# A change to a kernel

A Trainium2 kernel in raw Bass. Each change is traced through the code before it is run; then its result is given, and at the end why.

## The inputs

The reference program's inputs, by name, type and shape:

~~~text
x: float32 [128, 32, 512]
cond_128: float32 [128, 128]
fside_S_0: float32 [32]
L0_cond_W0: float32 [128, 128]
L0_cond_b0: float32 [128]
L0_cond_W1: float32 [128, 128]
L0_cond_b1: float32 [128]
L0_cond_W2: float32 [128, 8]
L0_cond_b2: float32 [8]
L0_cond_weight: float32 [8, 32, 32, 1]
L0_cond_bias_k: float32 [8, 32]
L0_ffn_A: float32 [4, 16, 512]
L0_ffn_B: float32 [4, 512, 16]
L0_ffn_Wr: float32 [4, 512]
L1_cond_weight: float32 [32, 8, 9]
L1_cond_c_weight: float32 [32, 128]
L1_ffn_w_gate: float32 [1376, 512]
L1_ffn_w_up: float32 [1376, 512]
L1_ffn_w_down: float32 [512, 1376]
~~~

## The kernel

This version passes the check below. Parts that the changes do not touch are left out, as marked.

~~~python
from contextlib import ExitStack
import numpy as np
import concourse.bass as bass
from concourse import mybir
ALU = mybir.AluOpType
ACT = mybir.ActivationFunctionType
AX = mybir.AxisListType
F32 = mybir.dt.float32
F16 = mybir.dt.float16
I32 = mybir.dt.int32
U16 = mybir.dt.uint16
RMAX = bass.bass_isa.ReduceOp.max
ds = bass.ds
P = 128
BATCH, CHAN, H = 128, 32, 512
TOK = BATCH * CHAN
TILES = TOK // P
BPT = P // CHAN
GT = 8
GROUPS = TILES // GT
SUP = 4
KTAP, PAD = 9, 4
KUP = 64.0
KT = H // P
EXP_N, TOPK, RANK, MIX_K = 4, 2, 16, 8
ER = EXP_N * RANK
AWN = ER + EXP_N
SCALE = 16.0 / 4.0
INNER = 1376
MT = -(-INNER // P)
INNER_P = MT * P
LAST = INNER - (MT - 1) * P
NC = 512
CHUNKS = TOK // NC
HALF = TOK // 2
BLK = 32
# ... lines 37 to 41 left out
WUP = 1024.0
VDN = 1.0 / 16.0
SIG_ONE = 65536.0
def constants():
# ... lines 46 to 50 left out
    before = np.broadcast_to((j < e).astype(np.float32).reshape(1, -1), (P, EXP_N * EXP_N))
    after = np.broadcast_to((j > e).astype(np.float32).reshape(1, -1), (P, EXP_N * EXP_N))
# ... lines 53 to 59 left out
def pick1(ap, i):
    if isinstance(i, int):
        return ap[:, i]
    one = ap[:, ds(i, 1)]
    return one.rearrange("p a b -> p (a b)") if len(one.shape) == 3 else one.rearrange("p a b c -> p (a b) c")
class Chain:
    def __init__(self, eng, sem):
        self.eng, self.sem, self.base, self.n = eng, sem, 0, 0
# ... lines 68 to 73 left out
    def then(self, ins):
        self(ins)
        self.settle()
# ... lines 77 to 79 left out
    def iteration(self, start, i, per):
        self.base, self.n = start + i * per, 0
    def end(self, start, count, per):
        assert self.n == per, (self.n, per)
        self.base, self.n = start + count * per, 0
def build(nc, a, out):
    with ExitStack() as ctx:
# ... lines 87 to 92 left out
        KB = 1024
        WT = 8 * INNER_P * 2
        O_A, O_B, O_WG, O_WU = 0, 64 * KB, 128 * KB, 128 * KB + WT
# ... lines 96 to 109 left out
        wgT = at(O_WG, [8, INNER_P], F16)
        wuT = at(O_WU, [8, INNER_P], F16)
        wdT = view(wd_region, 0, [MT, 2, H], F16)
        wdT8 = view(wd_region, 0, [MT, 8, P], F16)
        xT = at(O_B, [8, TOK], F16)
# ... lines 115 to 180 left out
        prep_a, prep_b = prep_buffers(wd_region, 0), prep_buffers(arena, O_A + 48 * KB)
# ... lines 182 to 186 left out
        gbuf = at(O_A, [2, TOK], F32)
        ubuf = at(O_A, [2, TOK], F32)
# ... lines 189 to 192 left out
        nv = at(O_WG, [2, HALF], F32)
# ... lines 194 to 221 left out
        gS = sb("gS", [P, MT], F32)
        uS = sb("uS", [P, MT], F32)
# ... lines 224 to 233 left out
        vm = sb("vm", [P, 4], F32)
        vmq = sb("vmq", [P, 2], U16)
        st2 = sb("st2", [P, 2], F32)
        ident = cst[:, C_ID:C_ID + P]
        bank = [ctx.enter_context(nc.psum_tensor(f"bank{i}", [P, 512], F32)) for i in range(8)]
        X, G, S, U, O = range(5)
        SC, INV, ZP, NSC, NINV = 0, 1, 2, 3, 4
        def par(which, col):
            return rg[:, which, col:col + 1]
# ... lines 243 to 273 left out
        s_x1o = sem("x1_stored")
        s_cv = sem("conv_done")
        s_cve = sem("conv_evacuated")
# ... lines 277 to 288 left out
        s_par = sem("range_known")
        s_vm = sem("largest_gate")
        s_vma = sem("largest_gate_act")
        xq_q = sem("x_quantised")
        xq_v = sem("x_integer")
        xq_hi = sem("x_high")
        xq_lo = sem("x_low")
        xq_t = sem("x_turned")
        xq_ed = sem("x_turned_copied_dve")
        xq_ea = sem("x_turned_copied_act")
        g_mm = sem("gate_mm")
        g_ev = sem("gate_evacuated")
        g_st = [sem(f"gate_stored{i}") for i in range(2)]
        g_rd = sem("gate_reduced")
        u_mm = sem("up_mm")
        u_ev = sem("up_evacuated")
        u_st = [sem(f"up_stored{i}") for i in range(2)]
        u_rd = sem("up_reduced")
# ... lines 307 to 311 left out
        s_pr = sem("gated_ready")
        s_pst = [sem(f"gated_stored{i}") for i in range(2)]
# ... lines 314 to 323 left out
        s_dmm = sem("down_mm")
        s_dev = sem("down_evacuated")
        s_x1i = [sem(f"x1_loaded{i}") for i in range(2)]
        s_out = [sem(f"out_stored{i}") for i in range(2)]
        N_SMALL = 15
        N_SLOT = ((MT + 1) // 2, MT // 2)
# ... lines 330 to 335 stand in the diff
            eng.sem_inc(s_none, 1)
        block = ctx.enter_context(nc.Block())
        @block.sync
        def _(sp):
            def small(dst, src):
                sp.dma_start(dst, src).then_inc(s_load, 16)
# ... lines 342 to 364 left out
            with sp.Fori(0, GROUPS - 1) as g:
                sp.wait_ge(s_y0, (g + 1) * GT)
                sp.dma_start(xin, x_v[:, ds((g + 1) * GT, GT), :]).then_inc(s_xin, 16)
                sp.wait_ge(s_x1, (g + 1) * GT + 2)
                sp.dma_start(rows[:, ds(g * GT, GT), :], xres).then_inc(s_x1o, 16)
                sp.wait_ge(s_lo0, g * 2 + 2)
                sp.wait_ge(s_x1o, g * 16 + 16)
                sp.dma_start(xres, x_v[:, ds((g + 1) * GT, GT), :]).then_inc(s_xres, 16)
                for s in range(2):
                    settle_wait(sp, (wn_used[s], g + 2))
                    sp.dma_start(wn[:, s], wg_v[ds(g * 2 * P + (2 + s) * P, P), :]).then_inc(wn_in[s], 16)
            sp.wait_ge(s_x1, GROUPS * GT + 2)
            sp.dma_start(rows[:, (GROUPS - 1) * GT:, :], xres).then_inc(s_x1o, 16)
# ... lines 378 to 384 left out
            sp.wait_ge(xq_q, CHUNKS)
            for s in range(2):
                sp.sem_inc(g_st[s], 16)
            def load_units(m):
                settle_wait(sp, (wn_used[0], m + U0 + 1))
                sp.dma_start(wn[:, 0], wu_v[ds(m * P, P), :]).then_inc(wn_in[0], 16)
                settle_wait(sp, (wn_used[1], m + U1 + 1))
                sp.dma_start(wn3[:, 1], wd_v[:, :, ds(m * P, P)]).then_inc(wn_in[1], 16)
            def load_last_units():
                sp.wait_ge(wn_used[0], MT - 1 + U0 + 1)
                sp.dma_start(wn[0:LAST, 0], wu_v[(MT - 1) * P:INNER, :]).then_inc(wn_in[0], 16)
                sp.wait_ge(wn_used[1], MT - 1 + U1 + 1)
                sp.dma_start(wn3[:, 1, :, 0:LAST], wd_v[:, :, (MT - 1) * P:INNER]).then_inc(wn_in[1], 16)
            gd_v, ud_v, sd_v, od_v = (t.rearrange("m p t -> p m t") for t in (gd, ud, sd, od))
            def store_gate(m, slot):
# ... lines 400 to 438 stand in the diff
            sp.wait_ge(s_pst[1], 16 + 16 * MT)
            sp.wait_ge(u_rd, 2 + MT)
            sp.sem_inc(s_pos[0], 16)
            sp.sem_inc(s_pos[1], 16)
            def load_factors(m, half):
                sp.dma_start(pin[:, half], pick1(sd_v, m)[:, half * HALF:(half + 1) * HALF])\
                    .then_inc(s_pin[half], 16)
                sp.dma_start(uin[:, half], pick1(ud_v, m)[:, half * HALF:(half + 1) * HALF])\
# ... lines 447 to 464 left out
            def load_chunk(c, slot):
                src = od_v[:, :, c * NC:(c + 1) * NC] if isinstance(c, int) else od_v[:, :, ds(c * NC, NC)]
                sp.dma_start(pd[:, slot].rearrange("p (m t) -> p m t", m=MT), src).then_inc(s_din[slot], 16)
# ... lines 468 to 476 left out
            sp.wait_ge(s_par, 5)
            sp.sem_inc(s_out[0], 16)
            sp.sem_inc(s_out[1], 16)
# ... lines 480 to 490 left out
            for s in range(2):
                sp.wait_ge(s_out[s], 16 + 16 * (CHUNKS // 2))
        @block.vector
        def _(dve):
# ... lines 495 to 501 left out
            ch(V.memset(wbd.rearrange("p a b c -> p (a b c)"), 0.0))
            ch(V.memset(st2[:, :], -3.0e38))
            V.memset(ones[:, :], 1.0).then_inc(s_zero, 1)
            ch.settle()
            dve.sem_inc(s_zero, 1)
            for s in range(2):
# ... lines 508 to 514 stand in the diff
            dve.sem_inc(s_sq, 1)
            dve.sem_inc(s_v2, 4)
            dve.sem_inc(s_dv, 1)
            dve.sem_inc(s_dev, 4)
            dve.wait_ge(s_load, 16 * N_SMALL)
            V.tensor_copy(id16[:, :], ident).then_inc(s_ev, 1)
# ... lines 521 to 523 left out
            V.tensor_copy(awT.rearrange("p a b -> p (a b)"), bank[1][:, 0:KT * AWN]).then_inc(s_ev, 1)
# ... lines 525 to 531 left out
            V.tensor_reduce(smx[:, 0:1], bank[7][:, 0:MIX_K], AX.X, ALU.max, negate=True).then_inc(s_ev, 1)
# ... lines 533 to 549 left out
            def power_of_two(dst, src):
                V_i = src.bitcast(I32)
                ch.then(V.tensor_scalar(dst.bitcast(I32), V_i, 0x7F800000, None, ALU.bitwise_and))
            dve.wait_ge(s_wdn, 16)
            ch.then(V.tensor_reduce(dR[:, :], wdnat, AX.X, ALU.max, apply_absolute_value=True))
            ch.then(V.tensor_scalar(dR[:, :], dR[:, :], 1.0 / WMAX, TINY, ALU.mult, ALU.max))
            power_of_two(dS[:, :], dR[:, :])
# ... lines 557 to 563 stand in the diff
                blocks = [NB, BLK]
                def b(v):
                    return v.unsqueeze(2).broadcast_to([P] + blocks)
                dve.wait_ge(wn_in[slot], (u + 1) * 16)
                ch.then(V.tensor_reduce(wsc[:, 0], w.rearrange("p (b k) -> p b k", k=BLK), AX.X, ALU.max,
                                        apply_absolute_value=True))
                ch.then(V.tensor_scalar(wsc[:, 1], wsc[:, 0], 1.0 / WMAX, TINY, ALU.mult, ALU.max))
                ch.then(V.reciprocal(wsc[:, 2], wsc[:, 1]))
                last = V.tensor_tensor(wi.rearrange("p (b k) -> p b k", k=BLK),
                                       w.rearrange("p (b k) -> p b k", k=BLK), b(wsc[:, 2]), ALU.mult)
                if clear:
                    ch.then(last)
                    pad = wn[LAST:P, 0] if slot == 0 else wn[:, 1].rearrange("p (t i) -> p t i", t=KT)[:, :, LAST:P]
                    last = V.memset(pad, 0.0)
                last.then_inc(wn_used[slot], 1)
                dve.wait_ge(wn_used[slot], u + 2)
                ch(V.tensor_scalar(wi, wi, MAGIC, MAGIC, ALU.add, ALU.subtract))
# ... lines 581 to 587 stand in the diff
                    ch.then(V.tensor_tensor(wsc[:, 3].rearrange("p (t b) -> p t b", t=KT),
                                            wsc[:, 1].rearrange("p (t b) -> p t b", t=KT),
                                            dR[:, :].unsqueeze(2).broadcast_to([P, KT, NB // KT]), ALU.mult))
                ch.then(V.tensor_tensor(wi.rearrange("p (b k) -> p b k", k=BLK),
                                        wi.rearrange("p (b k) -> p b k", k=BLK), b(wsc[:, 3]), ALU.mult))
                dve.wait_ge(hl_turned[slot], u + 1)
                ch.then(V.tensor_copy(wsp[:, slot, 0:H], wi))
                V.tensor_tensor(wsp[:, slot, H:2 * H], wi, wsp[:, slot, 0:H], ALU.subtract)\
                    .then_inc(hl_ready[slot], 1)
            dve.wait_ge(s_wk, 16 * 16)
            for half in range(2):
                for j in range(BPT):
                    r = slice(CHAN * j, CHAN * (j + 1))
                    src = wk[r].rearrange("p o k -> p k o")
# ... lines 602 to 618 left out
            Z_STEPS, G_STEPS = 2, 12
# ... lines 620 to 649 left out
            def add_delta(g):
# ... lines 651 to 654 left out
                for s in range(2):
                    settle_wait(dve, (s_hi0, g * 2 + s + 1))
                    ts = slice(s * SUP, (s + 1) * SUP)
                    V.tensor_tensor(xl0[:, ts, PAD:PAD + H], xres[:, ts], xh0[:, ts, PAD:PAD + H], ALU.subtract)\
                        .then_inc(s_lo0, 1)
            def y_range(g, s):
                dve.wait_ge(s_cve, g * GT + s * SUP + SUP + 2)
                at_ = g * GT + s * SUP
                v = y1[:, at_:at_ + SUP] if isinstance(g, int) else y1[:, ds(at_, SUP)]
                col = slice(g * 2 + s, g * 2 + s + 1) if isinstance(g, int) else ds(g * 2 + s, 1)
# ... lines 665 to 671 left out
            PER = Z_STEPS + G_STEPS + 4 + 2 * PREP_G
# ... lines 673 to 687 left out
            def known_range(which, n, k=None):
# ... lines 689 to 693 left out
                dve.sem_inc(s_st, 1)
# ... lines 695 to 706 left out
                ch.then(V.tensor_scalar(par(which, ZP), par(which, ZP), MAGIC, None, ALU.subtract))
                if k is not None:
                    ch.then(V.tensor_scalar(par(which, INV), par(which, INV), k, None, ALU.mult))
                ch.then(V.tensor_scalar(par(which, NSC), par(which, SC), -1.0, None, ALU.mult))
                ch.then(V.tensor_scalar(par(which, NINV), par(which, INV), -1.0, None, ALU.mult))
            known_range(X, 2 * GROUPS)
            dve.sem_inc(s_par, 1)
            ch.then(V.tensor_scalar(gS[:, :], gS[:, :], par(X, SC), 1.0 / (WUP * VDN), ALU.mult, ALU.mult))
# ... lines 715 to 769 stand in the diff
            V.tensor_scalar(vm[:, 0:1], vmq[:, 0:1], -1.0, par(G, ZP), ALU.mult, ALU.add).then_inc(s_vm, 1)
            dve.wait_ge(s_vma, 2)
            ch.then(V.tensor_scalar(vmq[:, 1:2], vm[:, 1:2], SIG_ONE, None, ALU.mult))
            ch.then(V.tensor_tensor(vm[:, 2:3], vm[:, 0:1], vmq[:, 1:2], ALU.mult))
            ch.then(V.tensor_scalar(st[:, S, 0:1], vm[:, 2:3], -1.0, None, ALU.mult))
            def gated(m, half):
                n = m * 2 + half
                dve.wait_ge(s_gq, n + 1)
                dve.wait_ge(s_pst[half], m * 16 + 16)
                V.tensor_scalar(nv[:, half], gq, -1.0, par(G, ZP), ALU.mult, ALU.add).then_inc(s_nv, 1)
                dve.wait_ge(s_sig, n + 1)
                V.tensor_scalar(sq, sig, SIG_ONE, None, ALU.mult).then_inc(s_sq, 1)
# ... lines 782 to 798 stand in the diff
            known_range(S, 0, k=vm[:, 3:4])
            dve.wait_ge(u_rd, 2 + MT)
            known_range(U, MT)
            dve.sem_inc(s_par, 2)
            def product(m, half):
                n = m * 2 + half
                dve.wait_ge(s_q2, n * 2 + 1)
                V.tensor_scalar(vg, qg[:, half], par(S, ZP), None, ALU.subtract).then_inc(s_v2, 1)
                dve.wait_ge(s_q2, n * 2 + 2)
                V.tensor_scalar(vu, qu[:, half], par(U, ZP), None, ALU.subtract).then_inc(s_v2, 1)
                settle_wait(dve, (s_v2, n * 2 + 2 + 4), (s_pos[half], m * 16 + 16))
                col = slice(n, n + 1) if isinstance(n, int) else ds(n, 1)
                V.tensor_tensor_reduce(prod[:, half], vg, vu, 1.0, st2[:, 1:2], ALU.mult, ALU.max,
                                       st2[:, 1:2]).then_inc(s_po, 1)
                dve.wait_ge(s_po, n + 1)
                ch(V.tensor_reduce(st_lo[:, col], prod[:, half], AX.X, ALU.min))
# ... lines 815 to 824 left out
            dve.sem_inc(s_par, 1)
            def d_integer(c, s):
                dve.wait_ge(s_dq, c + 1)
                dve.wait_ge(s_dhi, c + 1)
                V.tensor_scalar(vd, qd, par(O, ZP), VDN, ALU.subtract, ALU.mult).then_inc(s_dv, 1)
# ... lines 830 to 839 left out
            def d_room(pair, s):
                dve.wait_ge(s_x1i[s], pair * 16 + 16)
                dve.wait_ge(s_out[s], pair * 16 + 16)
            dve.wait_ge(s_par, 5)
            d_integer(0, 0)
            for t in range(KT):
                ch.then(V.tensor_scalar(dgS[:, :], ident, dS[:, t:t + 1], None, ALU.mult))
                dve.sem_inc(s_dg, 1)
# ... lines 848 to 856 left out
            for s in range(2):
                d_room((CHUNKS - 2) // 2, s)
                d_out(CHUNKS - 2 + s, s)
        @block.scalar
        def _(act):
            A = nc.scalar
            act.wait_ge(s_zero, 2)
            for j in range(BPT):
                for g in range(4):
                    r = 8 * g
# ... lines 867 to 873 stand in the diff
            act.sem_inc(u_ev, 4)
            act.sem_inc(s_dhi, 1)
            for s in range(2):
                act.sem_inc(wt_copied[s], 1)
            act.wait_ge(s_pe, PE_AT["h1"])
            A.activation(h1T, bank[5][:, 0:P], ACT.Gelu, bias=b01[:, 0:1]).then_inc(s_act, 1)
            act.wait_ge(s_pe, PE_AT["h2"])
            A.activation(h2T, bank[6][:, 0:P], ACT.Gelu, bias=b01[:, 1:2]).then_inc(s_act, 1)
# ... lines 882 to 884 left out
            def copy_weights(u, slot, dst):
                settle_wait(act, (hl_turned[slot], u + 2))
                A.activation(dst, bank[4 + slot][:, :].bitcast(F16).rearrange("p (a b) -> p a b", a=8), ACT.Copy)\
                    .then_inc(wt_copied[slot], 1)
            def y0_out(g):
                for t in range(GT):
# ... lines 891 to 893 left out
                    A.activation(y0T[:, t % 2], bank[t % 2][:, :], ACT.Copy).then_inc(s_y0e, 1)
            def gates_exp(g):
                act.wait_ge(s_d4, g + 1)
                A.activation(gate_t[:, 5, 0:GT * EXP_N], gate_t[:, 4, 0:GT * EXP_N], ACT.Exp).then_inc(s_exp, 1)
            def gmid_out(g):
                for h in range(2):
                    act.wait_ge(s_gt, g * 2 + h + 1)
                    A.activation(gmidT[0:ER, h * SUP:(h + 1) * SUP].rearrange("p a b -> p (a b)"),
                                 bank[4 + h][0:ER, :], ACT.Copy).then_inc(s_gte, 1)
            def x1_high(g):
                for s in range(2):
                    act.wait_ge(s_x1, g * GT + s * SUP + SUP + 2)
                    ts = slice(s * SUP, (s + 1) * SUP)
                    A.activation(xh0[:, ts, PAD:PAD + H], xres[:, ts], ACT.Copy).then_inc(s_hi0, 1)
            def conv_out(g, t):
                settle_wait(act, (s_cv, g * GT + t + 1))
                tile = g * GT + t
                bias = ctxcol[:, tile:tile + 1] if isinstance(g, int) else ctxcol[:, ds(tile, 1)]
                A.activation(pick1(y1, tile), bank[t % 2][:, :], ACT.Identity, bias=bias, scale=1.0 / KUP)\
                    .then_inc(s_cve, 1)
# ... lines 914 to 932 left out
            def x_quant(c):
                settle_wait(act, (xq_v, c + 1))
                v = y1[:, c * SUP:(c + 1) * SUP] if isinstance(c, int) else y1[:, ds(c * SUP, SUP)]
                A.activation(xq, v.rearrange("p a b -> p (a b)"), ACT.Identity, bias=par(X, ZP), scale=par(X, INV))\
                    .then_inc(xq_q, 1)
            def x_high(c, s):
                act.wait_ge(xq_v, c + 2)
# ... lines 940 to 964 stand in the diff
                    act.wait_ge(rd, m + 1)
                settle_wait(act, (mm, m * CHUNKS + c + 1))
# ... lines 967 to 991 stand in the diff
                act.wait_ge(s_nv, n + 1)
                A.activation(gq, graw[:, half], ACT.Identity, bias=par(G, ZP), scale=par(G, INV)).then_inc(s_gq, 1)
            def gate_sigmoid(m, half):
                n = m * 2 + half
                act.wait_ge(s_nv, n + 2)
                act.wait_ge(s_sq, n + 1)
                A.activation(sig, nv[:, half], ACT.Sigmoid, scale=par(G, NSC)).then_inc(s_sig, 1)
            def up_step(pair, slot):
# ... lines 1000 to 1015 stand in the diff
                    act.wait_ge(s_pin[half], m * 32 + 32)
                    act.wait_ge(s_v2, m * 4 + half * 2 + 2)
                    A.activation(qg[:, half], pin[:, half], ACT.Identity, bias=par(S, ZP), scale=par(S, NINV))\
                        .then_inc(s_q2, 1)
                    A.activation(qu[:, half], uin[:, half], ACT.Identity, bias=par(U, ZP), scale=par(U, INV))\
                        .then_inc(s_q2, 1)
            act.wait_ge(s_par, 5)
            with act.Fori(0, CHUNKS // 2) as i:
                for s in range(2):
# ... lines 1025 to 1027 left out
                    A.activation(qd, pd[:, s], ACT.Identity, bias=par(O, ZP), scale=par(O, INV)).then_inc(s_dq, 1)
                    act.wait_ge(s_dv, c + 2)
                    act.wait_ge(s_dmm, c * SUP + SUP)
                    A.activation(hd[:, s, 0:CH], vd, ACT.Copy).then_inc(s_dhi, 1)
        @block.gpsimd
        def _(pool):
            G_ = nc.gpsimd
            pc = Chain(pool, pch)
            def load(dst, src, signal):
                pool.dma_start(dst, src).then_inc(signal, 16)
# ... lines 1038 to 1075 left out
        def _(pe):
            T = nc.tensor
            for s in range(2):
                pe.sem_inc(hl_turned[s], 1)
            pe.sem_inc(xq_t, 2 * SUP)
            pe.sem_inc(s_dmm, 2 * SUP)
# ... lines 1082 to 1086 left out
            T.transpose(bank[0][:, 0:P], cond, ident).then_inc(s_pe, 1)
            for t in range(KT):
                last = T.transpose(bank[1][:, t * AWN:(t + 1) * AWN], aw[0:AWN, t * P:(t + 1) * P],
                                   cst[0:AWN, C_ID:C_ID + AWN])
            last.then_inc(s_pe, 1)
            for t in range(4):
                last = T.transpose(bank[2][0:ER, t * P:(t + 1) * P], bnat[:, t], ident)
            last.then_inc(s_pe, 1)
            for t in range(2):
                last = T.transpose(bank[3][:, t * P:(t + 1) * P], mixnat[:, t], ident)
            last.then_inc(s_pe, 1)
            T.transpose(bank[4][:, 0:CHAN], cw[0:CHAN, :], cst[0:CHAN, C_ID:C_ID + CHAN]).then_inc(s_pe, 1)
            pe.wait_ge(s_ev, EV_AT["condT"])
            T.matmul(bank[5][:, 0:P], w0, condT, start=True, stop=True).then_inc(s_pe, 1)
# ... lines 1101 to 1109 left out
            for b in range(BPT):
                last = T.matmul(bank[1][CHAN * b:CHAN * (b + 1), 0:TILES], biask[0:MIX_K, :], attT_v[:, b],
                                start=True, stop=True)
            last.then_inc(s_pe, 1)
            condT_v = condT.rearrange("d (t b) -> d b t", b=BPT)
            for b in range(BPT):
                last = T.matmul(bank[2][CHAN * b:CHAN * (b + 1), 0:TILES], cwT, condT_v[:, b], start=True, stop=True)
            last.then_inc(s_pe, 1)
# ... lines 1118 to 1120 left out
            for t in range(KT):
                last = T.matmul(bank[4][:, 0:AWN], ones[:, :], awT[:, t], start=(t == 0), stop=(t == KT - 1))
            last.then_inc(s_pe, 1)
            def turn(wsp, u, slot):
                pe.wait_ge(hl_ready[slot], u + 1)
                pe.wait_ge(wt_copied[slot], u + 1)
                for b in range(8):
                    last = T.transpose(b16(4 + slot)[:, b * P:(b + 1) * P], wsp[:, slot, b * P:(b + 1) * P], id16[:, :])
                last.then_inc(hl_turned[slot], 1)
            pe.wait_ge(s_ev, EV_AT["sumaw"])
            def y0(g, t):
                pe.wait_ge(s_y0e, g * GT + t + 1)
                for k in range(KT):
                    last = T.matmul(bank[t % 2][:, k * P:(k + 1) * P], xin[:, t, k * P:(k + 1) * P], mixbd[:, t],
                                    start=True, stop=True)
                last.then_inc(s_y0, 1)
            def z(g, t):
                pe.wait_ge(s_y0e, g * GT + t + 3)
                for k in range(KT):
                    last = T.matmul(bank[2 + t // SUP][:, (t % SUP) * AWN:(t % SUP + 1) * AWN],
                                    y0T[:, t % 2, k * P:(k + 1) * P], awT[:, k], start=(k == 0), stop=(k == KT - 1))
                last.then_inc(s_z1, 1)
            def mixed(g):
                pe.wait_ge(s_bd, g * BPT + BPT)
                pe.wait_ge(s_xin, g * 16 + 16)
                if not isinstance(g, int):
                    pe.wait_ge(s_cve, (g - 1) * GT + 2)
# ... lines 1148 to 1153 left out
            def delta(g):
                settle_wait(pe, (s_gm, g + 1), (wt_copied[0], g + 1), (wt_copied[1], g + 1))
                for h in range(2):
                    for t in range(SUP):
                        last = T.transpose(bank[4 + h][0:ER, t * P:(t + 1) * P], gmid[:, h * SUP + t], ident)
                    last.then_inc(s_gt, 1)
# ... lines 1160 to 1165 left out
            def convolve(g, t):
                if t % SUP == 0:
                    pe.wait_ge(s_lo0, g * 2 + t // SUP + 1)
                pe.wait_ge(s_cve, g * GT + t + 1)
                n = 0
                for k in range(KTAP):
                    for wh, half in ((0, xh0), (0, xl0), (1, xh0)):
                        last = T.matmul(bank[t % 2][:, :], wbd[:, wh, k], half[:, t, k:k + H], start=(n == 0),
                                        stop=(n == 3 * KTAP - 1))
                        n += 1
                last.then_inc(s_cv, 1)
            mixed(0)
            pe.wait_ge(s_wbd, BPT)
            with pe.Fori(0, GROUPS - 1) as g:
# ... lines 1180 to 1184 left out
                for s in range(2):
                    turn(prep_a[2], g, s)
            delta(GROUPS - 1)
            for t in range(GT):
                convolve(GROUPS - 1, t)
                m = TURN_AFTER.get(t)
                if m is not None:
                    turn(prep_a[2], m // 2, m % 2)
# ... lines 1193 to 1235 stand in the diff
                    .then_inc(s_row, 1)
            def down(c, s):
                pe.wait_ge(s_dlo, c + 1)
                for t in range(SUP):
                    pe.wait_ge(s_dev, c * SUP + t + 1)
                    n = 0
                    for m in range(MT):
                        for vh, wh in ((0, 0), (0, 1), (1, 0)):
                            o_ = vh * CH + m * NC + t * P
                            last = T.matmul(bank[t][:, :], hd[:, s, o_:o_ + P], wdT[:, m, wh], start=(n == 0),
                                            stop=(n == 3 * MT - 1))
                            n += 1
                    last.then_inc(s_dmm, 1)
            pe.wait_ge(u_ev, MT * CHUNKS + 4)
# ... lines 1250 to 1268 left out
~~~

## The check

Each version is built for the chip and then run in the instruction-level simulator with its race detector on. The run must end, and the outputs must be finite and agree with the reference within bounds. A version can fail by a data race, a semaphore race, a deadlock, NaN or inf, wrong values, a read of memory that it has not written, or a refusal by the build. The simulator fills memory that was never written with NaN and refuses most reads of bytes that still belong to an earlier tile.

## Change 1, to the kernel above

~~~diff
--- before.py
+++ after.py
@@ -330,6 +330,8 @@
         U0, U1 = N_SLOT
         TURN_AFTER = {t: 2 * (GROUPS - 1) + k for k, t in enumerate((2, 3, 5, 6, 7))}
         assert max(TURN_AFTER.values()) == MT - 1
+        UNIT_AFTER = {5: 0, 7: 1}
+        LAST_UNIT_AFTER = {2: 0, 4: 1}
         def settle_wait(eng, *waits):
             for s, v in waits:
                 eng.wait_ge(s, v)
@@ -400,39 +402,47 @@
                 sp.wait_ge(g_ev, (m + 1) * CHUNKS + 4)
                 sp.dma_start(pick1(gd_v, m), gbuf[:, slot]).then_inc(g_st[slot], 16)
             load_units(0)
+            store_gate(0, 0)
             with sp.Fori(0, (MT - 3) // 2) as i:
                 for s in range(2):
                     load_units(i * 2 + s + 1)
-                    store_gate(i * 2 + s, s)
+                    store_gate(i * 2 + s + 1, 1 - s)
             load_units(MT - 2)
-            store_gate(MT - 3, 0)
+            store_gate(MT - 2, 1)
             load_last_units()
-            store_gate(MT - 2, 1)
             store_gate(MT - 1, 0)
             def load_gate(m, half):
                 sp.wait_ge(s_gq, m * 2 + half - 1)
                 sp.dma_start(graw[:, half], pick1(gd_v, m)[:, half * HALF:(half + 1) * HALF])\
                     .then_inc(s_gin[half], 16)
+            def store_gated(m, half):
+                settle_wait(sp, (s_pr, m * 2 + half + 1))
+                sp.dma_start(pick1(sd_v, m)[:, half * HALF:(half + 1) * HALF], nv[:, half]).then_inc(s_pst[half], 16)
             def store_up(m, slot):
                 sp.wait_ge(u_ev, (m + 1) * CHUNKS + 4)
                 sp.dma_start(pick1(ud_v, m), ubuf[:, slot]).then_inc(u_st[slot], 16)
-                for half in range(2):
-                    sp.wait_ge(s_pr, m * 2 + half + 1)
-                    sp.dma_start(pick1(sd_v, m)[:, half * HALF:(half + 1) * HALF], nv[:, half])\
-                        .then_inc(s_pst[half], 16)
+            def up_step(m, slot, last=False):
+                load_gate(m, 1)
+                store_gated(m - 1, 1)
+                if not last:
+                    load_gate(m + 1, 0)
+                store_gated(m, 0)
+                store_up(m, slot)
             for s in range(2):
                 sp.wait_ge(g_st[s], 16 + 16 * N_SLOT[s])
                 sp.sem_inc(u_st[s], 16)
-            sp.sem_inc(s_pst[0], 16)
-            sp.sem_inc(s_pst[1], 16)
+                sp.sem_inc(s_pst[s], 16)
             for half in range(2):
                 sp.dma_start(graw[:, half], gd_v[:, 0, half * HALF:(half + 1) * HALF]).then_inc(s_gin[half], 16)
-            with sp.Fori(0, (MT - 1) // 2) as i:
-                for s in range(2):
-                    for half in range(2):
-                        load_gate(i * 2 + s + 1, half)
-                    store_up(i * 2 + s, s)
-            store_up(MT - 1, 0)
+            load_gate(1, 0)
+            store_gated(0, 0)
+            store_up(0, 0)
+            with sp.Fori(0, (MT - 3) // 2) as i:
+                for s in range(2):
+                    up_step(i * 2 + s + 1, 1 - s)
+            up_step(MT - 2, 1)
+            up_step(MT - 1, 0, last=True)
+            store_gated(MT - 1, 1)
             for s in range(2):
                 sp.wait_ge(u_st[s], 16 + 16 * N_SLOT[s])
             sp.wait_ge(s_pst[0], 16 + 16 * MT)
@@ -508,7 +518,7 @@
                 dve.sem_inc(wn_used[s], 1)
             dve.sem_inc(s_x1, 2)
             dve.sem_inc(xq_v, 1)
-            dve.sem_inc(xq_ed, 2)
+            dve.sem_inc(xq_ed, 3)
             dve.sem_inc(g_rd, 2)
             dve.sem_inc(u_rd, 2)
             dve.sem_inc(s_nv, 1)
@@ -557,7 +567,7 @@
             ch.then(V.reciprocal(dR[:, :], dS[:, :]))
             ch.then(V.tensor_scalar(dR[:, :], dR[:, :], WUP, None, ALU.mult))
             PREP_G, PREP_D = 11, 7
-            def prep(buffers, u, slot, norm, clear=False):
+            def prep(buffers, u, slot, norm, clear=False, factor=None):
                 wn, wint, wsp, wsc = buffers
                 w = wn[:, slot]
                 wi = wint[:, slot]
@@ -581,7 +591,10 @@
                 if norm is not None:
                     ch.then(V.tensor_reduce(wsc[:, 4, 0:1], wsc[:, 1], AX.X, ALU.max))
                     power_of_two(wsc[:, 4, 1:2], wsc[:, 4, 0:1])
-                    ch(V.tensor_scalar(norm, wsc[:, 4, 1:2], 1.0, None, ALU.mult))
+                    if factor is None:
+                        ch(V.tensor_scalar(norm, wsc[:, 4, 1:2], 1.0, None, ALU.mult))
+                    else:
+                        ch(V.tensor_scalar(norm, wsc[:, 4, 1:2], factor, 1.0 / (WUP * VDN), ALU.mult, ALU.mult))
                     ch.then(V.reciprocal(rS[:, slot], wsc[:, 4, 1:2]))
                     ch.then(V.tensor_scalar(wsc[:, 3], wsc[:, 1], rS[:, slot], WUP, ALU.mult, ALU.mult))
                 else:
@@ -715,55 +728,58 @@
             def x_integer(c, s):
                 dve.wait_ge(xq_q, c + 1)
                 dve.wait_ge(xq_hi, c + 1)
+                if not (isinstance(c, int) and c < 2):
+                    dve.wait_ge(xq_lo, c - 1)
                 V.tensor_scalar(xv[:, s], xq, par(X, ZP), VDN, ALU.subtract, ALU.mult).then_inc(xq_v, 1)
             def x_low(c, s):
                 dve.wait_ge(xq_hi, c + 3)
                 dve.wait_ge(xq_t, c * SUP + SUP)
                 V.tensor_tensor(xhl[:, s, 1], xv[:, s], xhl[:, s, 0], ALU.subtract).then_inc(xq_lo, 1)
-            def x_copy(eng, c, ts, copied):
-                for t in ts:
-                    eng.wait_ge(xq_t, c * SUP + t + 1 + 2 * SUP)
+            def x_copy(c):
+                for t in range(3):
+                    dve.wait_ge(xq_t, c * SUP + t + 1 + 2 * SUP)
                     tile = c * SUP + t
                     dst = xT[:, :, tile * P:(tile + 1) * P] if isinstance(c, int) else xT[:, :, ds(tile * P, P)]
                     src = bank[4 + t][:, :].bitcast(F16).rearrange("p (a b) -> p a b", a=8)
-                    if eng is dve:
-                        V.tensor_copy(dst, src).then_inc(copied, 1)
-                    else:
-                        nc.scalar.activation(dst, src, ACT.Copy).then_inc(copied, 1)
+                    V.tensor_copy(dst, src).then_inc(xq_ed, 1)
             dve.wait_ge(s_x1o, 16 * GROUPS)
             dve.wait_ge(s_par, 1)
             x_integer(0, 0)
+            x_low(0, 0)
+            x_integer(1, 1)
             with dve.Fori(0, (CHUNKS - 2) // 2) as i:
                 for s in range(2):
-                    c = i * 2 + s
-                    x_low(c, s)
-                    x_integer(c + 1, 1 - s)
-                    x_copy(dve, c, (0, 1), xq_ed)
-            x_low(CHUNKS - 2, 0)
-            x_integer(CHUNKS - 1, 1)
-            x_copy(dve, CHUNKS - 2, (0, 1), xq_ed)
+                    c = i * 2 + s + 1
+                    x_low(c, 1 - s)
+                    x_integer(c + 1, s)
+                    x_copy(c - 1)
             x_low(CHUNKS - 1, 1)
-            x_copy(dve, CHUNKS - 1, (0, 1), xq_ed)
+            x_copy(CHUNKS - 2)
+            x_copy(CHUNKS - 1)
             def raw_range(m, buf, slot, ev, rd):
                 dve.wait_ge(ev, m * CHUNKS + CHUNKS + 4)
                 col = slice(m, m + 1) if isinstance(m, int) else ds(m, 1)
                 ch(V.tensor_reduce(st_hi[:, col], buf[:, slot], AX.X, ALU.max))
                 V.tensor_reduce(st_lo[:, col], buf[:, slot], AX.X, ALU.min).then_inc(rd, 1)
-            def gate_step(m, slot, clear=False):
-                prep(prep_b, m + U0, 0, uS[:, m:m + 1] if isinstance(m, int) else uS[:, ds(m, 1)], clear)
+            def units(m, clear=False):
+                prep(prep_b, m + U0, 0, uS[:, m:m + 1] if isinstance(m, int) else uS[:, ds(m, 1)], clear,
+                     factor=par(X, SC))
                 prep(prep_b, m + U1, 1, None, clear)
-                raw_range(m, gbuf, slot, g_ev, g_rd)
+            raw_range(0, gbuf, 0, g_ev, g_rd)
             start = ch.start()
+            PER = 2 * (PREP_G + PREP_D + 1)
             with dve.Fori(0, (MT - 3) // 2) as i:
-                ch.iteration(start, i, 2 * (PREP_G + PREP_D + 1))
-                for s in range(2):
-                    gate_step(i * 2 + s, s)
-            ch.end(start, (MT - 3) // 2, 2 * (PREP_G + PREP_D + 1))
-            gate_step(MT - 3, 0)
-            gate_step(MT - 2, 1, clear=True)
-            gate_step(MT - 1, 0)
+                ch.iteration(start, i, PER)
+                for s in range(2):
+                    units(i * 2 + s)
+                    raw_range(i * 2 + s + 1, gbuf, 1 - s, g_ev, g_rd)
+            ch.end(start, (MT - 3) // 2, PER)
+            units(MT - 3)
+            raw_range(MT - 2, gbuf, 1, g_ev, g_rd)
+            units(MT - 2, clear=True)
+            units(MT - 1)
+            raw_range(MT - 1, gbuf, 0, g_ev, g_rd)
             dve.wait_ge(g_rd, 2 + MT)
-            ch.then(V.tensor_scalar(uS[:, :], uS[:, :], par(X, SC), 1.0 / (WUP * VDN), ALU.mult, ALU.mult))
             known_range(G, MT)
             dve.sem_inc(s_par, 1)
             dve.wait_ge(s_vma, 1)
@@ -782,17 +798,18 @@
                 settle_wait(dve, (s_sq, n + 2))
                 V.tensor_tensor_reduce(nv[:, half], nv[:, half], sq, 1.0, st2[:, 0:1], ALU.mult, ALU.max,
                                        st2[:, 0:1]).then_inc(s_pr, 1)
-            def up_step(m, slot):
-                for half in range(2):
-                    gated(m, half)
-                raw_range(m, ubuf, slot, u_ev, u_rd)
+            gated(0, 0)
+            raw_range(0, ubuf, 0, u_ev, u_rd)
             start = ch.start()
             with dve.Fori(0, (MT - 1) // 2) as i:
                 ch.iteration(start, i, 2)
                 for s in range(2):
-                    up_step(i * 2 + s, s)
+                    m = i * 2 + s + 1
+                    gated(m - 1, 1)
+                    gated(m, 0)
+                    raw_range(m, ubuf, 1 - s, u_ev, u_rd)
             ch.end(start, (MT - 1) // 2, 2)
-            up_step(MT - 1, 0)
+            gated(MT - 1, 1)
             dve.wait_ge(s_pr, 2 * MT)
             ch(V.tensor_scalar(st[:, S, 1:2], st2[:, 0:1], 1.0, None, ALU.mult))
             ch.then(V.tensor_scalar(vm[:, 3:4], par(G, SC), 1.0 / SIG_ONE, None, ALU.mult))
@@ -867,7 +884,7 @@
                     act.dma_start(wk[CHAN * j + r:CHAN * j + r + 8, r:r + 8, :],
                                   a["L1_cond_weight"][r:r + 8].rearrange("o i k -> i o k")).then_inc(s_wk, 16)
             act.sem_inc(xq_hi, 2)
-            act.sem_inc(xq_ea, 2)
+            act.sem_inc(xq_ea, 1)
             act.sem_inc(s_y0e, 2)
             act.sem_inc(s_cve, 2)
             act.sem_inc(g_ev, 4)
@@ -940,25 +957,39 @@
                 act.wait_ge(xq_t, c * SUP + SUP)
                 A.activation(xhl[:, s, 0], xv[:, s], ACT.Copy).then_inc(xq_hi, 1)
             def x_copy(c):
-                for t in (2, 3):
-                    settle_wait(act, (xq_t, c * SUP + t + 1 + 2 * SUP))
-                    tile = c * SUP + t
-                    dst = xT[:, :, tile * P:(tile + 1) * P] if isinstance(c, int) else xT[:, :, ds(tile * P, P)]
-                    A.activation(dst, bank[4 + t][:, :].bitcast(F16).rearrange("p (a b) -> p a b", a=8), ACT.Copy)\
-                        .then_inc(xq_ea, 1)
+                settle_wait(act, (xq_t, c * SUP + SUP + 2 * SUP))
+                tile = c * SUP + SUP - 1
+                dst = xT[:, :, tile * P:(tile + 1) * P] if isinstance(c, int) else xT[:, :, ds(tile * P, P)]
+                A.activation(dst, bank[7][:, :].bitcast(F16).rearrange("p (a b) -> p a b", a=8), ACT.Copy)\
+                    .then_inc(xq_ea, 1)
+            def first_gate_out(c, s):
+                settle_wait(act, (g_mm, c + 1))
+                dst = gbuf[:, 0, c * NC:(c + 1) * NC] if isinstance(c, int) else gbuf[:, 0, ds(c * NC, NC)]
+                A.activation(dst, bank[s][:, :], ACT.Copy, scale=gS[:, 0:1]).then_inc(g_ev, 1)
             act.wait_ge(s_par, 1)
-            act.wait_ge(s_x1o, 16 * GROUPS)
             x_quant(0)
-            with act.Fori(0, (CHUNKS - 2) // 2) as i:
-                for s in range(2):
-                    x_high(i * 2 + s, s)
-                    x_quant(i * 2 + s + 1)
-                    x_copy(i * 2 + s)
+            x_high(0, 0)
+            x_quant(1)
+            x_high(1, 1)
+            x_quant(2)
+            x_copy(0)
+            with act.Fori(0, (CHUNKS - 4) // 2) as i:
+                for s in range(2):
+                    c = i * 2 + s + 2
+                    x_high(c, s)
+                    x_quant(c + 1)
+                    x_copy(c - 1)
+                    first_gate_out(c - 2, s)
             x_high(CHUNKS - 2, 0)
             x_quant(CHUNKS - 1)
+            x_copy(CHUNKS - 3)
+            first_gate_out(CHUNKS - 4, 0)
+            x_high(CHUNKS - 1, 1)
             x_copy(CHUNKS - 2)
-            x_high(CHUNKS - 1, 1)
+            first_gate_out(CHUNKS - 3, 1)
             x_copy(CHUNKS - 1)
+            first_gate_out(CHUNKS - 2, 0)
+            first_gate_out(CHUNKS - 1, 1)
             def raw_out(pair, m, slot, c, buf, mm, ev, rd, stored, scale):
                 if c == 0:
                     act.wait_ge(stored[slot], pair * 16 + 16)
@@ -967,25 +998,22 @@
                 col = scale[:, m:m + 1] if isinstance(m, int) else scale[:, ds(m, 1)]
                 A.activation(buf[:, slot, c * NC:(c + 1) * NC], bank[c % 4][:, :], ACT.Copy, scale=col)\
                     .then_inc(ev, 1)
+            def copy_unit(m, slot):
+                if slot == 0:
+                    copy_weights(m + U0, 0, wuT[:, :, m * P:(m + 1) * P] if isinstance(m, int) else
+                                 wuT[:, :, ds(m * P, P)])
+                else:
+                    copy_weights(m + U1, 1, wdT8[:, m] if isinstance(m, int) else
+                                 wdT8[:, ds(m, 1)].rearrange("p a b c -> p (a b) c"))
             def gate_step(pair, slot):
                 m = pair * 2 + slot
                 for c in range(CHUNKS):
                     raw_out(pair, m, slot, c, gbuf, g_mm, g_ev, g_rd, g_st, gS)
-                    if c == 3:
-                        dst = wuT[:, :, m * P:(m + 1) * P] if isinstance(m, int) else wuT[:, :, ds(m * P, P)]
-                        copy_weights(m + U0, 0, dst)
-                    if c == 7:
-                        dst = wdT8[:, m] if isinstance(m, int) else \
-                            wdT8[:, ds(m, 1)].rearrange("p a b c -> p (a b) c")
-                        copy_weights(m + U1, 1, dst)
+                    if c in UNIT_AFTER:
+                        copy_unit(m - 1, UNIT_AFTER[c])
             with act.Fori(0, (MT - 1) // 2) as i:
-                for s in range(2):
-                    gate_step(i, s)
-            gate_step((MT - 1) // 2, 0)
-            act.wait_ge(s_par, 2)
-            A.activation(vmq[:, 0:1], par(G, 5), ACT.Identity, bias=par(G, ZP), scale=par(G, INV)).then_inc(s_vma, 1)
-            act.wait_ge(s_vm, 1)
-            A.activation(vm[:, 1:2], vm[:, 0:1], ACT.Sigmoid, scale=par(G, NSC)).then_inc(s_vma, 1)
+                gate_step(i, 1)
+                gate_step(i + 1, 0)
             def gate_quant(m, half):
                 n = m * 2 + half
                 act.wait_ge(s_gin[half], m * 16 + 16)
@@ -1000,16 +1028,31 @@
                 m = pair * 2 + slot
                 for c in range(CHUNKS):
                     raw_out(pair, m, slot, c, ubuf, u_mm, u_ev, u_rd, u_st, uS)
-                    if c == 1 or c == 5:
-                        gate_quant(m, c // 4)
-                    if c == 3 or c == 7:
-                        gate_sigmoid(m, c // 4)
-            for s in range(2):
-                act.wait_ge(g_st[s], 16 + 16 * N_SLOT[s])
+                    if isinstance(m, int):
+                        if c in LAST_UNIT_AFTER:
+                            copy_unit(MT - 1, LAST_UNIT_AFTER[c])
+                        if c == 5:
+                            act.wait_ge(s_par, 2)
+                            A.activation(vmq[:, 0:1], par(G, 5), ACT.Identity, bias=par(G, ZP), scale=par(G, INV))\
+                                .then_inc(s_vma, 1)
+                            act.wait_ge(s_vm, 1)
+                            A.activation(vm[:, 1:2], vm[:, 0:1], ACT.Sigmoid, scale=par(G, NSC)).then_inc(s_vma, 1)
+                            for s in range(2):
+                                act.wait_ge(g_st[s], 16 + 16 * N_SLOT[s])
+                    elif c == 1:
+                        gate_quant(m - 1, 1)
+                    elif c == 3:
+                        gate_sigmoid(m - 1, 1)
+                    if c == 5:
+                        gate_quant(m, 0)
+                    if c == 7:
+                        gate_sigmoid(m, 0)
+            up_step(0, 0)
             with act.Fori(0, (MT - 1) // 2) as i:
-                for s in range(2):
-                    up_step(i, s)
-            up_step((MT - 1) // 2, 0)
+                up_step(i, 1)
+                up_step(i + 1, 0)
+            gate_quant(MT - 1, 1)
+            gate_sigmoid(MT - 1, 1)
             act.wait_ge(s_par, 4)
             with act.Fori(0, MT) as m:
                 for half in range(2):
@@ -1193,43 +1236,54 @@
             def x_turn(c, s):
                 pe.wait_ge(xq_lo, c + 1)
                 for t in range(SUP):
-                    copied = xq_ed if t < 2 else xq_ea
-                    pe.wait_ge(copied, c * 2 + t % 2 + 1)
+                    if t < 3:
+                        pe.wait_ge(xq_ed, c * 3 + t + 1)
+                    else:
+                        pe.wait_ge(xq_ea, c + 1)
                     for b in range(8):
                         src = xhl[:, s, b // KT, t * H + (b % KT) * P:t * H + (b % KT + 1) * P]
                         last = T.transpose(b16(4 + t)[:, b * P:(b + 1) * P], src, id16[:, :])
                     last.then_inc(xq_t, 1)
             pe.wait_ge(wt_copied[0], U0 + 1)
             pe.wait_ge(wt_copied[1], U1 + 1)
-            with pe.Fori(0, CHUNKS // 2) as i:
-                for s in range(2):
-                    x_turn(i * 2 + s, s)
-            def project(m, w, mm, ev, units):
+            def product(w, m, rhs_of, dst):
+                n = 0
+                for k in range(KT):
+                    for wh, xh in ((0, 0), (0, 1), (1, 0)):
+                        blk = wh * KT + k
+                        lhs = w[:, blk, m * P:(m + 1) * P] if isinstance(m, int) else w[:, blk, ds(m * P, P)]
+                        last = T.matmul(dst, lhs, rhs_of(xh * KT + k), start=(n == 0), stop=(n == 3 * KT - 1))
+                        n += 1
+                return last
+            def first_gate(c, s):
+                settle_wait(pe, (xq_ed, c * 3 + 6), (xq_ea, c + 2), (g_ev, c + 3))
+                product(wgT, 0, lambda b: xT[:, b, c * NC:(c + 1) * NC] if isinstance(c, int) else
+                        xT[:, b, ds(c * NC, NC)], bank[s][:, :]).then_inc(g_mm, 1)
+            pe.wait_ge(s_cve, GROUPS * GT + 2)
+            x_turn(0, 0)
+            with pe.Fori(0, (CHUNKS - 2) // 2) as i:
+                for s in range(2):
+                    x_turn(i * 2 + s + 1, 1 - s)
+                    first_gate(i * 2 + s, s)
+            x_turn(CHUNKS - 1, 1)
+            first_gate(CHUNKS - 2, 0)
+            first_gate(CHUNKS - 1, 1)
+            def project(m, w, mm, ev, unit=None, after=UNIT_AFTER):
                 for c in range(CHUNKS):
-                    pe.wait_ge(xq_ed, c * 2 + 4)
-                    pe.wait_ge(xq_ea, c * 2 + 4)
                     pe.wait_ge(ev, m * CHUNKS + c + 1)
-                    n = 0
-                    for k in range(KT):
-                        for wh, xh in ((0, 0), (0, 1), (1, 0)):
-                            blk = wh * KT + k
-                            lhs = w[:, blk, m * P:(m + 1) * P] if isinstance(m, int) else w[:, blk, ds(m * P, P)]
-                            last = T.matmul(bank[c % 4][:, :], lhs, xT[:, xh * KT + k, c * NC:(c + 1) * NC],
-                                            start=(n == 0), stop=(n == 3 * KT - 1))
-                            n += 1
-                    last.then_inc(mm, 1)
-                    if units and c == 3:
-                        turn(prep_b[2], m + U0, 0)
-                    if units and c == 7:
-                        turn(prep_b[2], m + U1, 1)
-            pe.wait_ge(s_cve, GROUPS * GT + 2)
-            with pe.Fori(0, MT) as m:
-                project(m, wgT, g_mm, g_ev, True)
+                    product(w, m, lambda b: xT[:, b, c * NC:(c + 1) * NC], bank[c % 4][:, :]).then_inc(mm, 1)
+                    if unit is not None and c in after:
+                        slot = after[c]
+                        turn(prep_b[2], unit + (U0, U1)[slot], slot)
+            pe.wait_ge(g_ev, CHUNKS + 4)
+            with pe.Fori(0, MT - 1) as i:
+                project(i + 1, wgT, g_mm, g_ev, i)
+            pe.wait_ge(g_ev, MT * CHUNKS + 4)
+            project(0, wuT, u_mm, u_ev, MT - 1, LAST_UNIT_AFTER)
             pe.wait_ge(wt_copied[0], U0 + MT + 1)
+            with pe.Fori(0, MT - 1) as i:
+                project(i + 1, wuT, u_mm, u_ev)
             pe.wait_ge(wt_copied[1], U1 + MT + 1)
-            pe.wait_ge(g_ev, MT * CHUNKS + 4)
-            with pe.Fori(0, MT) as m:
-                project(m, wuT, u_mm, u_ev, False)
             for t in range(KT):
                 pe.wait_ge(s_dg, t + 1)
                 T.matmul(bank[7][:, t * P:(t + 1) * P], ones[:, :], dgS[:, :], start=True, stop=True)\
~~~

### Trace

1. Hunks in diff order.
- Tables `UNIT_AFTER = {5: 0, 7: 1}`, `LAST_UNIT_AFTER = {2: 0, 4: 1}`.
- SP: `store_gate` moves up one unit; `store_gated` is split from `store_up`; the `load_gate` order changes (`g_st`, `u_st`, `s_pst`, `s_gin`, `s_pr`).
- DVE seed of `xq_ed` goes from 2 to 3.
- `prep` gets `factor`, writing a scaled `uS`.
- DVE x phase is skewed and copies three tiles per chunk; gate preps become `units(m)` interleaved with `raw_range`; the final `uS` scaling goes.
- DVE up phase: `gated` is skewed by a half.
- ACT seed of `xq_ea` is 1. The x phase is skewed, one copy per chunk, and `first_gate_out` writes `gbuf[:, 0]`. The `s_x1o` wait goes.
- ACT gate steps cover m = 1..10. `up_step(0, 0)` comes before the `s_par` 2 wait, which moves inside it at c == 5.
- PE: `first_gate` on banks 0/1, `project` for 1..10, then `project(0, wuT, ...)` with unit 10 turned inside.
Constants: MT = 11, CHUNKS = 8, SUP = 4, U0 = 6, U1 = 5.

2. X phase, turned copies. `pe.wait_ge(xq_ed, c * 3 + t + 1)`: seed 3, so c=0 t=2 needs 3 and passes; c=1 t=0 needs 4, which is copy (0,0). c=7 t=2 needs 24, which is copy (6,2). `xq_ea` needs c + 1: seed 1 plus copies 0..c-1. `first_gate(c)` needs 3c+6 and c+2, exactly chunk c copied; at c=7 these are 27 and 9, the totals. Banks 4..7 are protected.

3. Banks 0/1 in `first_gate`: `(g_ev, c + 3)` with seed 4 means output c-2 is evacuated. c=0,1 need 3,4 and pass; c=7 needs 10 = 4+6. `pe.wait_ge(s_cve, GROUPS * GT + 2)` now stands before `x_turn(0, 0)`, so the convolution's banks are clear. `pe.wait_ge(g_ev, CHUNKS + 4)` = 12 before `project(1)` closes the move from two banks to four.

4. Can the x phase deadlock? DVE: integer 0, low 0, integer 1, then low c, integer c+1, copy c-1 for c = 1..6, then low 7, copy 6, copy 7. ACT: q0 h0 q1 h1 q2 copy0; for c = 2..5: h(c), q(c+1), copy(c-1), out(c-2); then h6 q7 copy5 out4 h7 copy6 out5 copy7 out6 out7. `out(0)` needs `x_turn(1)` on PE, hence low 1, hence h1, already issued. `out(5)` needs `x_turn(6)`, hence h6, issued. `first_gate(7)` needs copy 7 on both engines, each reachable after `x_turn(7)`. Every chunk appears once; no cycle.

5. Are `xv` and `xq` overwritten early? `x_integer(c)` waits `xq_lo` c-1 (low c-2 done) and `xq_hi` c+1 (high c-2 done). `x_quant(c)` waits `xq_v` c+1, integer c-1 done. Closed. The removed ACT wait on `s_x1o` matters only if `xq` overlaps `xres`; the placement of `xq` is left out. ACT writes to `xhl` and `xT` still follow DVE's `dve.wait_ge(s_x1o, 16 * GROUPS)` through `xq_v` and `xq_t`.

6. `first_gate_out(c)` writes bytes 2c..2c+2 KiB of the arena at O_A. If `y1` lies there, those bytes belong to its chunk c//4, quantised before `g_mm` reaches c+1. `gS` was scaled by DVE before its first `x_integer`, so `g_mm` orders that read too.

7. Gate phase. SP: load 0, store 0, then load m, store m for m = 1..8, load 9, store 9 slot 1, load 10, store 10 slot 0. Stores per slot are 6 and 5, matching `N_SLOT`. DVE: range 0, then units(i), range(i+1) for i = 0..7, units 8, range 9, units 9 (clear), units 10, range 10. PE turns unit i in `project(i+1)`; DVE reaches `units(i)` after `raw_range(i)`, which needs only gate i. No cycle. The clear sits on the unit before the partial load, so pad rows are zero before `load_last_units`.

8. `uS`: `factor=par(X, SC)` is a [P,1] fp32 scalar and the second scalar is an immediate; each column is scaled once and the old full scaling is gone. One Chain instruction either way, so PREP_G = 11 stands. Closed.

9. Buffer reuse within the gate phase. `act.wait_ge(rd, m + 1)` with `g_rd` seeded 2: gate 10 needs 11, meaning range 8 has completed (2+9). `stored[0]` needs 5*16+16 = 96, five stores of slot 0. Slot 0 is then free for gate 10.

10. Gate to up. Both buffers are one memory: `gbuf = at(O_A, [2, TOK], F32)` and `ubuf = at(O_A, [2, TOK], F32)`. Gate 10's last reader on DVE is `raw_range(MT - 1, gbuf, 0, g_ev, g_rd)`, two reductions over all of slot 0. ACT's next instructions are now `up_step(0, 0)`, whose c = 0 writes `ubuf[:, 0, 0:512]`. What makes it wait for those reductions?
- `act.wait_ge(stored[slot], ...)`: `u_st[0]` >= 16, posted by SP after `g_st[0]` reaches 16+96 = 112. That orders the DMA's read, not DVE's.
- `act.wait_ge(rd, m + 1)`: `u_rd` >= 1, met at once by `dve.sem_inc(u_rd, 2)`.
- `settle_wait(act, (mm, ...))`: `u_mm` >= 1. PE waited `g_ev` >= 92 and `u_ev` >= 1 (seed 4). Neither comes from DVE's ranges.

11. Does an indirect chain close it? PE's turn of unit 10 waits `hl_ready`, signalled by `units(10)`, which DVE issues before `raw_range(10)`, and that turn comes only after c = 2. It says nothing about the later reductions. The old order had `act.wait_ge(s_par, 2)` before all up steps, and DVE posts that after `dve.wait_ge(g_rd, 2 + MT)` and `known_range(G, MT)`. The new wait stands at c == 5, after the writes for c = 0..5. The engines run independently unless a semaphore joins them, per the Trainium skill's big-picture page, so nothing orders these writes with the reads.

12. Likely timing: `units(10)` slot 1 waits `hl_turned[1]` for unit 9, turned only after gate 10's c = 7, so range 10 starts late. ACT may write c = 0..2 as soon as the slot 0 store lands and the first up products finish. The window is real as well as unordered.

13. Remaining up phase. Slot 1 is first rewritten in `up_step(i, 1)`, after the c == 5 wait, so range 9 is closed. PE reading `wuT` column 0: `turn` of unit 1 waited `wt_copied[0]` >= U0+2, unit 0 copied. `load_gate(1, 0)` needs `s_gq` >= 1, given at c == 5 of step 0; `store_gated(0, 0)` needs `s_pr` 1, after the sigmoid at c == 7. No deadlock there.

14. Weighing: the x-phase skew and gate counts hold. The unordered pair is ACT's write of `ubuf[:, 0]` chunks 0..5 for up unit 0 against DVE's reductions of `gbuf[:, 0]` for gate unit 10. It exists on every schedule and precedes any comparison of values, though it could also corrupt the gate range. The forecast is a report from the race detector.

Verdict before the run: it fails with a data race (chance of passing: 4 in 100).

### Result

The version failed with a data race.

~~~text
RaceCondition: Single-core race (core 0)
WRITE(sb_arena) without proper synchronization with prior op READ(sb_arena) which is DVE instruction #630, but this WRITE is only synchronized with DVE instructions through #606.
Prior Instruction I-1571 : DVE TensorReduce out=[dt.float32@sb_st_lo_set+10:[[22, 128], [1, 1]]] in=[dt.float32@sb_arena_set:[[44032, 128], [1, 4096]]] op=AluOpType.min axis=AxisListType.X  update:S[gate_reduced]++1
Current Instruction I-2721 : ACT Activation out=[dt.float32@sb_arena_set:[[44032, 128], [1, 512]]] in=[dt.float32@bank0_set:[[512, 128], [1, 512]], 0, dt.float32@sb_uS_set:[[11, 128], [1, 1]], 0] func=ActivationFunctionType.Copy  update:S[up_evacuated]++1
~~~

## Trying a fix

Steps 10 and 11 found it. ACT I-2721, writing `[1, 512]` per partition of `sb_arena`, is c = 0 of `up_step(0, 0)`. DVE #630, the min over `[1, 4096]` that increments `gate_reduced`, belongs to `raw_range(MT - 1, gbuf, 0, g_ev, g_rd)`. ACT was joined to DVE only through #606.

~~~diff
--- before.py
+++ after.py
@@ -1048,4 +1048,5 @@
                     if c == 7:
                         gate_sigmoid(m, 0)
+            act.wait_ge(g_rd, 2 + MT)
             up_step(0, 0)
             with act.Fori(0, (MT - 1) // 2) as i:
~~~

With two seeded counts and eleven ranges, `g_rd` reaches 13 only when the last min reduction ends, so ACT's first up write follows both reductions. `units(10)` needs unit 9's turns in `project(10)`, and the last range needs `g_ev` 92; neither needs an up output, so no cycle forms. The other halves of the up skew count out. The remaining risk is a second overlap among left-out arena buffers that this race hid. Chance of passing: 86 in 100.

The patched version passed the check.

The pass confirms that the missing order was ACT's on the last range of gate 10, and that the wait closes no cycle; the patched version was not run on a chip. The patch cures the fault. It gives up the overlap of up unit 0's first evacuations with that range, while PE can still issue the first four up products. SP could instead wait for `g_rd` 13 before its `sp.sem_inc(u_st[s], 16)` for slot 0 (not run).

## Why change 1 failed

The deciding rule comes from the code: two names over one buffer need an order from every reader under the old name, DMA or compute, to the first writer under the new one; here the compute reader's was missing. Before the change, `act.wait_ge(s_par, 2)` ahead of all up steps gave it. The Trainium skill's big-picture page calls unsynchronised concurrent access a real hazard, so a chip could compute gate 10's range from up values (not run).

The trace in hindsight. Steps 10 and 11 decided it, and both hold. Recounted: `g_st[0]` ends at 112, PE waits for `g_ev` 92, gate 10 waits for `g_rd` 11, and chunks 0 to 5 precede the moved wait. The patched version supports the deadlock and count closures of steps 2 to 4, 7 and 13, as it keeps those lines. Step 5 left the placement of `xq` open and step 6 that of `y1`, both on left-out lines; the patched version passes without ACT's `s_x1o` wait too. The timing in step 12 was not measured.

To carry over. When a phase starts before a wait that used to precede it, and two names share one buffer, check for each first write that it is ordered, directly or through a chain of waits, after the last reads of that slot under the old name, by each engine and by DMA. Of those reads, the wait on the store here covers only the DMA's, and a new phase's counter that a seed posted before those reads already satisfies covers none of them.
